# A change to a kernel

A Trainium2 kernel in raw Bass. Each change is traced through the code before it is run; then its result is given, and at the end why.

## The inputs

From the reference program:

~~~python
kernel_name = 'mk_lm_tower_d1_tok_ids2048_r4_6b1248'
_drawn_inputs = setup_inputs
def setup_inputs(seed: int=0):
    np.random.seed(seed)
    _w = jnp.asarray
    def _rec_inputs():
        import jax
        import jax.numpy as jnp
        _rk = jax.random.key(seed)
        x = jax.random.randint(jax.random.fold_in(_rk, 1), (4, 1024), 0, 168, jnp.int32)
        return x
    x = _rec_inputs()
    def _L0_tok_setup():
        import jax, jax.numpy as jnp
        import numpy as np
        NUM_SLOTS = 168
        NUM_CATS = 512
        BATCH, SEQ = (128, 200)
        key = jax.random.key(seed)
        k1, k2 = jax.random.split(key)
        inputs_hour = jax.random.randint(k1, (BATCH, SEQ), 0, NUM_SLOTS)
        catid_time_matrix = jax.random.normal(k2, (NUM_SLOTS, NUM_CATS), dtype=jnp.float32)
        return {'inputs_hour': inputs_hour, 'catid_time_matrix': catid_time_matrix}
    _L0_tok_all = _L0_tok_setup()
    _L0_tok_in = {k: v for k, v in _L0_tok_all.items() if k in ('catid_time_matrix',)}
    del _L0_tok_all
    def _L0_attn_setup():
        import jax, jax.numpy as jnp
        import numpy as np
        import math
        NUM_HEADS = 16
        key = jax.random.key(seed)
        ks = jax.random.split(key, 5)
        B, S, D = (2, 512, 512)
        scale = 1.0 / math.sqrt(D)
        return {'x': jax.random.normal(ks[0], (B, S, D), dtype=jnp.float32), 'Wq': jax.random.normal(ks[1], (D, D), dtype=jnp.float32) * scale, 'Wk': jax.random.normal(ks[2], (D, D), dtype=jnp.float32) * scale, 'Wv': jax.random.normal(ks[3], (D, D), dtype=jnp.float32) * scale, 'Wp': jax.random.normal(ks[4], (D, D), dtype=jnp.float32) * scale}
    _L0_attn_all = _L0_attn_setup()
    _L0_attn_in = {k: v for k, v in _L0_attn_all.items() if k in ('Wq', 'Wk', 'Wv', 'Wp')}
    del _L0_attn_all
    def _L0_ffn_setup():
        import jax, jax.numpy as jnp
        import numpy as np
        B, S, D_IN, D_OUT = (4, 512, 512, 512)
        EPS = 1e-10
        key = jax.random.key(seed)
        kx, kw, kb = jax.random.split(key, 3)
        x = jax.random.normal(kx, (B, S, D_IN), dtype=jnp.float32)
        weight = jax.random.normal(kw, (D_OUT, D_IN), dtype=jnp.float32) * 0.02
        bias = jax.random.normal(kb, (D_OUT,), dtype=jnp.float32) * 0.02
        return {'x': x, 'weight': weight, 'bias': bias}
    _L0_ffn_all = _L0_ffn_setup()
    _L0_ffn_in = {k: v for k, v in _L0_ffn_all.items() if k in ('weight', 'bias')}
    del _L0_ffn_all
    return {'x': x, 'L0_tok_catid_time_matrix': _L0_tok_in['catid_time_matrix'], 'L0_attn_Wq': _L0_attn_in['Wq'], 'L0_attn_Wk': _L0_attn_in['Wk'], 'L0_attn_Wv': _L0_attn_in['Wv'], 'L0_attn_Wp': _L0_attn_in['Wp'], 'L0_ffn_weight': _L0_ffn_in['weight'], 'L0_ffn_bias': _L0_ffn_in['bias']}
def setup_inputs(seed=0):
    import zlib
    import numpy as np
    out = dict(_drawn_inputs(seed))
    spreads = {}
    factors = {}
    for name, (base, spread) in spreads.items():
        noise = np.random.default_rng([zlib.crc32(name.encode()), seed]).standard_normal(out[name].shape)
        drawn = base * np.exp(spread * noise) if base else spread * noise
        out[name] = jnp.asarray(drawn.astype(out[name].dtype))
    for name, factor in factors.items():
        out[name] = (out[name] * factor).astype(out[name].dtype)
    return out
~~~

## The kernel

This version passes the check below. Parts that the changes do not touch are left out, as marked.

~~~python
from contextlib import ExitStack
import concourse.bass as bass
from concourse import mybir
ALU = mybir.AluOpType
ACT = mybir.ActivationFunctionType
AX = mybir.AxisListType
F32 = mybir.dt.float32
F16 = mybir.dt.float16
BF16 = mybir.dt.bfloat16
I32 = mybir.dt.int32
U32 = mybir.dt.uint32
ABSMAX = bass.bass_isa.ReduceOp.absmax
RADD = bass.bass_isa.ReduceOp.add
P = 128
LN_EPS = 1e-5
QUANT_EPS = 1e-10
NEG = -1e30
EXPONENT = 0x7F800000
X_SCALE = 1024.0
def lm_tower_kernel(nc, ids, table, wq_t, wk_t, wv_t, wp_t, wf_t, bias, out, probs_dram):
    B, S = ids.shape
    T, D = table.shape
    H = 16
    HD = D // H
    TB = T - P
    NT = B * S // P
    TPB = S // P
    PAIRS = NT // 2
    KC = D // P
    HG = 3
    NG = -(-H // HG)
    SLOTS = 2 * NG
    GU = H // 2
    heads = [list(range(HG * g, min(HG * g + HG, H))) for g in range(NG)]
    HB0 = HG * (NG // 2)
    V1 = HD + 1
    LT, LA = 2, 3
    O_AT, H_AT, N_AT, XT_AT, Y_AT, OUT_AT = LA + 5, LA + 7, LA + 9, LA + 10, LA + 11, LA + 13
    INV_SQRT = float(HD) ** -0.5
    ctx = ExitStack()
    with ctx:
        def sb(name, shape, dt):
            return ctx.enter_context(nc.sbuf_tensor(name, shape, dt))
        def sem(name):
            return ctx.enter_context(nc.semaphore(name))
        def pb(name):
            return ctx.enter_context(nc.psum_tensor(name, [P, 512], F32))
# ... lines 48 to 58 left out
        ident = sb("ident", [P, P], F32)
# ... lines 60 to 80 left out
        down = sb("down", [P, 2], F32)
        downs = sb("downs", [P, 2], F32)
        qs = sb("qs", [P, 2, D], F32)
        qstack = sb("qstack", [P, 2, H, 4, HD], F16)
        ks = sb("ks", [P, KC, T], F32)
        khi = sb("khi", [P, KC, T], F16)
        klo = sb("klo", [P, KC, T], F16)
# ... lines 88 to 90 left out
        v_rest = sb("v_rest", [HG * TB, NG, HG * V1], F32)
# ... lines 92 to 100 left out
        count = sb("count", [P, NT, T], F32)
        mask = sb("mask", [P, NT, T], BF16)
        NW, NWT = 3, 3
        q4 = sb("q4", [P, H, 2 * P], F16)
        gm = sb("gm", [P, 4, HG], F32)
        count_now = sb("count_now", [P, 2, T], F32)
        W = sb("W", [P, NW, HG, T], F32)
        WC = sb("WC", [P, NW, HG * T], F32)
        WT = sb("WT", [P, NWT, 4, P], F32)
# ... lines 110 to 124 left out
        sc = [pb("sc0"), pb("sc1")]
        ring = [pb("ring0"), pb("ring1")]
        av = [pb("av0"), pb("av1")]
# ... lines 128 to 131 left out
        s_probs, s_pdram, s_st0, s_var0, s_rstd0, s_lnt = (sem(n) for n in ("probs_set", "probs_stored", "st0_set", "var0_set", "rstd0_set", "lnt_set"))
        s_lntt_ps, s_lntt, s_q_ps, s_k_ps, s_v_ps = (sem(n) for n in ("lntT_psum", "lntT_set", "q_psum", "k_psum", "v_psum"))
        s_amax, s_gmax, s_kmax, s_up, s_down = (sem(n) for n in ("amax_set", "gmax_set", "kmax_set", "up_set", "down_set"))
        s_qs, s_qhi, s_qlo, s_qst = (sem(n) for n in ("qs_set", "qhi_set", "qlo_set", "qstack_set"))
        s_ks, s_khi, s_klo, s_kst = (sem(n) for n in ("ks_set", "khi_set", "klo_set", "kstack_in"))
        s_va, s_vb, s_vrest = (sem(n) for n in ("va_set", "vb_set", "vrest_in"))
        s_wps, s_wphi, s_wplo = (sem(n) for n in ("wps_set", "wphi_set", "wplo_set"))
        s_wabs, s_wsum, s_thr, s_wneg, s_wtern = (sem(n) for n in ("wabs_set", "wsum_set", "thr_set", "wneg_set", "wtern_set"))
        s_ohrow, s_ohcol, s_ohsum, s_cnt_ps, s_cnt, s_mask = (sem(n) for n in ("ohrow_set", "ohcol_set", "ohsum_set", "count_psum", "count_set", "mask_set"))
        s_ring_in, s_ring_out = sem("ring_filled"), sem("ring_evacuated")
        s_score, s_gm, s_sub, s_e, s_w = (sem(n) for n in ("scores_ready", "max_ready", "shifted", "exp_ready", "weighted"))
        s_av, s_now = sem("attended"), sem("count_now_set")
        s_rden, s_o, s_ot, s_ohi, s_olo = (sem(n) for n in ("rden_set", "o_ready", "oT_psum", "ohi_ready", "olo_ready"))
        s_h, s_h2, s_st, s_mv, s_vs, s_rstd, s_h2b = (sem(n) for n in ("h_psum", "h2_ready", "stats_ready", "meanvar_ready", "varscaled", "rstd_ready", "h2b_ready"))
# ... lines 146 to 150 left out
        def known(p):
            return p.__class__ is int
        def group_behind(p, j, lag):
            back = (j - lag) // SLOTS
            q, jj = p + back, (j - lag) % SLOTS
            if known(p) and not 0 <= q < PAIRS:
                return None
            return q, jj
        def tile_behind(p, j, at):
            if (j - at) % NG:
                return None
            d = (j - at) // NG
            q, s = p + d // 2, d % 2
            if known(p) and not 0 <= q < PAIRS:
                return None
            return q, s
        def gkey(p, j, more=0):
            return p * SLOTS + (j + more)
        def nkey(p, s, more=0):
            return p * 2 + (s + more)
        def wait(eng, s, value):
            if not known(value) or value > 0:
                eng.wait_ge(s, value)
        def units_after(j):
            g = j - NG
            if g < 0:
                return []
            done = min(HG * (g + 1), H) // 2
            return list(range(min(HG * g, H) // 2, done))
        uses = []
        for j in range(SLOTS):
            uses.append(("t", j))
            uses += [("g", u) for u in units_after(j)]
        PER_PAIR = len(uses)
        def ring_index(p, kind, i):
            if known(p) and p < 0:
                return i
            at = uses.index((kind, i))
            if known(p) and p >= PAIRS - 1:
                lost = (GU if p == PAIRS else 0) + sum(k == "g" for k, _ in uses[:at]) * (p == PAIRS - 1)
                return GU - LT + PER_PAIR * p + at - lost
            return p * PER_PAIR + (GU - LT + at)
        def ring_bank(kind, i):
            return (GU - LT + uses.index((kind, i))) % 2
        def ring_of_group(p, j):
            return ring_index(p + (j + LT) // SLOTS, "t", (j + LT) % SLOTS)
        def ring_of_unit(p, u):
            return ring_index(p - 1, "g", u)
        assert PER_PAIR % 2 == 0 and (GU - LT) % 2 == 0
        def bank_at(p, kind, i):
            if known(p):
                return ring[ring_index(p, kind, i) % 2]
            return ring[ring_bank(kind, i)]
        block = ctx.enter_context(nc.Block())
        @block.sync
        def _(sp):
            sp.dma_start(tbl[:, 0, :], table[0:P, :]).then_inc(s_tbl, 16)
# ... lines 208 to 226 left out
            for a in range(HG):
                n = len(range(a, H, HG))
                sp.dma_start(v_rest[TB * a:TB * a + TB, 0:n, V1 * a:V1 * a + V1], v_b[:, a::HG, :]).then_inc(s_vrest, 16)
            def stores(p):
                for j in range(SLOTS):
                    if (t := tile_behind(p, j, OUT_AT)) is not None:
                        q, s = t
                        sp.wait_ge(s_out, nkey(q, s, 1))
                        sp.dma_start(out_rows[bass.ds(q * (2 * P) + s * P, P), :], y[:, s, :]).then_inc(s_store[s], 16)
            stores(0)
            with sp.Fori(1, PAIRS - 1) as p:
                stores(p)
            stores(PAIRS - 1)
            stores(PAIRS)
            for s in range(2):
                sp.wait_ge(s_store[s], 16 * PAIRS)
        @block.gpsimd
        def _(pool):
# ... lines 245 to 267 left out
            def fetch_ids(q, s):
                nc.gpsimd.tensor_copy(prow_id[:, s:s + 1], ids_col[:, bass.ds(q * 2 + s, 1)]).then_inc(s_pid, 1)
# ... lines 270 to 285 left out
            pool.wait_ge(s_bias, 16)
            def body(p):
                for j in range(SLOTS):
                    if (t := group_behind(p, j, 1)) is not None:
                        q, jj = t
                        s, n = jj // NG, len(heads[jj % NG])
                        if jj % NG == 0:
                            wait(pool, s_w, gkey(q, jj, -NG) * 2)
                            nc.gpsimd.tensor_copy(count_now[:, s:s + 1, :],
                                                  count[:, bass.ds(q * 2 + s, 1), :]).then_inc(s_now, 1)
                            pool.wait_ge(s_now, nkey(q, s, 1))
                        pool.wait_ge(s_e, gkey(q, jj, 1))
                        if not known(q) or gkey(q, jj) >= NW:
                            pool.wait_ge(s_ring_in, ring_of_group(q + (jj - NW) // SLOTS, (jj - NW) % SLOTS) + 1)
                        c = count_now[:, s:s + 1, :]
                        w = W[:, jj % NW, 0:n, :]
                        wide = WC[:, jj % NW, 0:n * P].rearrange("p (a t) -> p a t", a=n)
                        rest = WC[:, jj % NW, HG * P:HG * P + n * TB].rearrange("p (a t) -> p a t", a=n)
                        nc.gpsimd.tensor_tensor(wide, w[:, :, 0:P], c[:, :, 0:P].to_broadcast([P, n, P]), ALU.mult).then_inc(s_w, 1)
                        nc.gpsimd.tensor_tensor(rest, w[:, :, P:T], c[:, :, P:T].to_broadcast([P, n, TB]), ALU.mult).then_inc(s_w, 1)
                    if (t := tile_behind(p, j, N_AT)) is not None:
                        q, s = t
                        more = not known(q) or q < PAIRS - 1
                        if more:
                            pool.wait_ge(s_h2, nkey(q, s, 1))
                            fetch_ids(q + 1, s)
                        pool.wait_ge(s_vs, nkey(q, s, 1))
                        wait(pool, s_xn, nkey(q, s, -1))
                        nc.gpsimd.tensor_tensor(rstd[:, s:s + 1], vs[:, s:s + 1], neg_half[:, 0:1],
                                                ALU.pow).then_inc(s_rstd, 1)
                        wait(pool, s_out, nkey(q, s, -1))
                        if more:
                            pool.wait_ge(s_pid, nkey(q, s, 3))
                        nc.gpsimd.tensor_tensor(h2b[:, s, :], h2[:, s, :], bias_b[:], ALU.add).then_inc(s_h2b, 1)
                        if more:
                            fetch(s)
            body(0)
            body(1)
            with pool.Fori(2, PAIRS - 1) as p:
                body(p)
            body(PAIRS - 1)
            body(PAIRS)
        @block.scalar
        def _(act):
            act.dma_start(ids_row[:], ids_flat.rearrange("(a n) -> a n", a=1).to_broadcast([P, B * S])).then_inc(s_ids_row, 16)
            act.dma_start(wq[:], wq_t.rearrange("(c p) n -> p c n", p=P)).then_inc(s_wq, 16)
# ... lines 332 to 340 left out
            for c in range(TPB):
# ... lines 342 to 347 left out
                if c == 0:
                    act.wait_ge(s_zero, 3)
                    for kc, n in ((0, P), (1, TB)):
                        act.wait_ge(s_qs, kc + 1)
                        src = qs[0:n, kc, :].rearrange("p (h d) -> p h d", h=H)
                        nc.scalar.copy(qstack[0:n, kc, :, 0, :], src).then_inc(s_qhi, 1)
                        nc.scalar.copy(qstack[0:n, kc, :, 2, :], src).then_inc(s_qst, 1)
                    act.wait_ge(s_ks, 2)
                    nc.scalar.copy(khi[:], ks[:]).then_inc(s_khi, 1)
            def evacuate_gather(u, bank):
                nc.scalar.copy(q4[:, 2 * u:2 * u + 2, :],
                               bank[:].rearrange("p (h i) -> p h i", h=2)).then_inc(s_ring_out, 1)
            for u in range(GU):
                act.wait_ge(s_ring_in, u + 1)
                evacuate_gather(u, ring[u % 2])
# ... lines 363 to 365 left out
            def body(p):
                for j in range(SLOTS):
                    if (t := group_behind(p, j, LT)) is not None:
                        q, jj = t
                        act.wait_ge(s_ring_in, ring_index(p, "t", j) + 1)
                        wait(act, s_av, gkey(q, jj, 1 - NWT))
                        bank = bank_at(p, "t", j)
                        if len(heads[jj % NG]) == HG:
                            nc.scalar.copy(WT[:, jj % NWT, 0:3, :],
                                           bank[:, 0:3 * P].rearrange("p (a i) -> p a i", a=3))
                            nc.scalar.copy(WT[0:HG * TB, jj % NWT, 3, :], bank[0:HG * TB, 3 * P:4 * P]).then_inc(s_ring_out, 1)
                        else:
                            nc.scalar.copy(WT[:, jj % NWT, 0, :], bank[:, 0:P])
                            nc.scalar.copy(WT[0:TB, jj % NWT, 3, :], bank[0:TB, 3 * P:4 * P]).then_inc(s_ring_out, 1)
                    if not known(p) or p < PAIRS - 1:
                        for u in units_after(j):
                            act.wait_ge(s_ring_in, ring_index(p, "g", u) + 1)
                            evacuate_gather(u, bank_at(p, "g", u))
                    if (t := tile_behind(p, j, O_AT + 1)) is not None:
                        q, s = t
                        act.wait_ge(s_ot, nkey(q, s, 1))
                        wait(act, s_h, nkey(q, s, -1))
                        nc.scalar.copy(o_hi[:, s], tl[s][:].rearrange("p (c i) -> p c i", c=KC)).then_inc(s_ohi, 1)
                    if (t := tile_behind(p, j, XT_AT)) is not None:
                        q, s = t
                        act.wait_ge(s_xt, nkey(q, s, 1))
                        wait(act, s_y, nkey(q, s, -1))
                        nc.scalar.copy(x_hi[:, s], tl[s][:].rearrange("p (c i) -> p c i", c=KC)).then_inc(s_xhi, 1)
                    if (t := group_behind(p, j, 0)) is not None:
                        n = len(heads[j % NG])
                        act.wait_ge(s_sub, gkey(p, j, 1))
                        w = W[:, j % NW, 0:n, :]
                        nc.scalar.activation(w, w, ACT.Exp, scale=down[:, 0:1]).then_inc(s_e, 1)
            body(0)
            body(1)
            with act.Fori(2, PAIRS - 1) as p:
                body(p)
            body(PAIRS - 1)
            body(PAIRS)
        @block.vector
        def _(dve):
            dve.wait_ge(s_tbl, 32)
            for c, n in ((0, P), (1, TB)):
# ... lines 409 to 479 left out
            for kc, n in ((0, P), (1, TB)):
                dve.wait_ge(s_qs, kc + 1)
                dve.wait_ge(s_qhi, kc + 1)
                nc.vector.tensor_tensor(qstack[0:n, kc, :, 1, :], qs[0:n, kc, :].rearrange("p (h d) -> p h d", h=H),
                                        qstack[0:n, kc, :, 0, :], ALU.subtract).then_inc(s_qlo, 1)
                dve.wait_ge(s_qlo, kc + 1)
                nc.vector.tensor_copy(qstack[0:n, kc, :, 3, :], qstack[0:n, kc, :, 1, :]).then_inc(s_qst, 1)
            dve.wait_ge(s_khi, 1)
            dve.wait_ge(s_ks, 2)
            nc.vector.tensor_tensor(klo[:], ks[:], khi[:], ALU.subtract).then_inc(s_klo, 1)
# ... lines 490 to 521 left out
            dve.wait_ge(s_down, 1)
            def body(p):
                for j in range(SLOTS):
                    if group_behind(p, j, 0) is not None:
                        n = len(heads[j % NG])
                        dve.wait_ge(s_score, gkey(p, j, 1))
                        bank = sc[j % 2][:, 0:n * T].rearrange("p (a t) -> p a t", a=n)
                        nc.vector.tensor_reduce(gm[:, j % 4, 0:n], bank, AX.X, ALU.max).then_inc(s_gm, 1)
                        dve.wait_ge(s_gm, gkey(p, j, 1))
                        wait(dve, s_w, gkey(p, j, 1 - NW) * 2)
                        nc.vector.tensor_tensor(W[:, j % NW, 0:n, :], bank,
                                                gm[:, j % 4, 0:n].unsqueeze(2).to_broadcast([P, n, T]),
                                                ALU.subtract).then_inc(s_sub, 1)
                    if (t := tile_behind(p, j, O_AT)) is not None:
                        q, s = t
                        dve.wait_ge(s_av, gkey(q, NG * s + NG - 1, 1))
# ... lines 538 to 544 left out
                            nc.vector.tensor_tensor(
                                o32[:, s, HD * h0:HD * h1].rearrange("p (h d) -> p h d", d=HD), a[:, :, 0:HD],
                                rden[:, s, h0:h1].unsqueeze(2).to_broadcast([P, h1 - h0, HD]), ALU.mult).then_inc(s_o, 1)
                    if (t := tile_behind(p, j, O_AT + 1)) is not None:
                        q, s = t
                        dve.wait_ge(s_ohi, nkey(q, s, 1))
                        wait(dve, s_h, nkey(q, s, -1))
# ... lines 552 to 572 left out
                        wait(dve, s_xt, nkey(q, s, -1))
                        nc.vector.tensor_scalar(xn[:, s, :], h2[:, s, :], mv[:, s, 0:1], rstd[:, s:s + 1],
                                                ALU.subtract, ALU.mult).then_inc(s_xn, 1)
                    if (t := tile_behind(p, j, Y_AT)) is not None:
                        q, s = t
                        dve.wait_ge(s_xhi, nkey(q, s, 1))
                        wait(dve, s_y, nkey(q, s, -1))
# ... lines 580 to 585 left out
                        wait(dve, s_store[s], q * 16)
                        nc.vector.scalar_tensor_tensor(out=y[:, s, :], in0=tl[s][:], scalar=thr[:, 3:4],
                                                       in1=h2b[:, s, :], op0=ALU.mult, op1=ALU.add).then_inc(s_out, 1)
            body(0)
            body(1)
            with dve.Fori(2, PAIRS - 1) as p:
                body(p)
            body(PAIRS - 1)
            body(PAIRS)
        @block.tensor
        def _(pe):
            pe.wait_ge(s_const, 10)
            pe.wait_ge(s_lnt, 2)
# ... lines 599 to 631 left out
                                              start=False, stop=True)
                    mm.then_inc(s_cnt_ps, 1)
            def gather(pair, u, bank):
                for a in range(2):
                    for kc in range(2):
                        rhs = oh_row[:, kc, bass.ds(pair * (2 * P), 2 * P)]
                        mm = nc.tensor.matmul(bank[:, a * 2 * P:(a + 1) * 2 * P],
                                              qstack[:, kc, 2 * u + a, :, :].rearrange("p r d -> p (r d)"), rhs,
                                              start=(kc == 0), stop=(kc == 1))
                mm.then_inc(s_ring_in, 1)
            pe.wait_ge(s_ohrow, 2)
            pe.wait_ge(s_qst, 4)
            pe.wait_ge(s_qhi, 2)
            pe.wait_ge(s_zero, 3)
            pe.wait_ge(s_va, 2)
# ... lines 647 to 653 left out
            def scores(p, j):
                s, g = j // NG, j % NG
                n = len(heads[g])
                pe.wait_ge(s_ring_out, ring_of_unit(p, heads[g][-1] // 2) + 1)
                wait(pe, s_sub, gkey(p, j, -1))
                m = mask[:, bass.ds(p * 2 + s, 1), :].to_broadcast([P, n, T])
                nc.tensor.matmul(sc[j % 2][:, 0:n * T], ident16[:], m, start=True, stop=False, skip_group_check=True)
                for a, h in enumerate(heads[g]):
# ... lines 662 to 664 left out
            def transposes(p, j):
                q, jj = group_behind(p, j, LT)
                n = len(heads[jj % NG])
                e = ring_index(p, "t", j)
                pe.wait_ge(s_ring_out, e - 1)
                pe.wait_ge(s_w, gkey(q, jj, 1) * 2)
                bank, w = bank_at(p, "t", j), WC[:, jj % NW, :]
                for a in range(n):
                    nc.tensor.transpose(bank[:, a * P:a * P + P], w[:, a * P:a * P + P], ident[:])
                nc.tensor.transpose(bank[0:n * TB, 3 * P:4 * P], w[:, HG * P:HG * P + n * TB], ident[:]).then_inc(s_ring_in, 1)
            def attend(q, jj):
                s, g = jj // NG, jj % NG
                n = len(heads[g])
                pe.wait_ge(s_ring_out, ring_of_group(q, jj) + 1)
                if g == 0:
                    wait(pe, s_o, nkey(q, s) * 2)
                b = 0 if heads[g][0] < HB0 else 1
                first = heads[g][0] in (0, HB0)
                for a, h in enumerate(heads[g]):
                    at = V1 * (h - HB0 * b)
                    nc.tensor.matmul(av[b][:, at:at + V1], WT[:, jj % NWT, a, :], v_a[:, h, :],
                                     start=(first and a == 0), stop=False, skip_group_check=True)
                at = V1 * (heads[g][0] - HB0 * b)
                nc.tensor.matmul(av[b][:, at:at + n * V1], WT[0:n * TB, jj % NWT, 3, :], v_rest[0:n * TB, g, 0:n * V1],
                                 start=False, stop=(g in (NG // 2 - 1, NG - 1)), skip_group_check=True).then_inc(s_av, 1)
            def turn(src, s):
                for c in range(KC):
                    mm = nc.tensor.transpose(tl[s][:, c * P:c * P + P], src[:, s, c * P:c * P + P], ident[:])
                return mm
# ... lines 694 to 699 left out
            def body(p):
                for j in range(SLOTS):
                    if group_behind(p, j, 0) is not None:
                        scores(p, j)
                    if group_behind(p, j, LT) is not None:
                        transposes(p, j)
                    if not known(p) or p < PAIRS - 1:
                        for u in units_after(j):
                            pe.wait_ge(s_ring_out, ring_index(p, "g", u) - 1)
                            gather(p + 1, u, bank_at(p, "g", u))
                    if (t := group_behind(p, j, LA)) is not None:
                        attend(*t)
                    if (t := tile_behind(p, j, O_AT + 1)) is not None:
                        q, s = t
                        pe.wait_ge(s_o, nkey(q, s) * 2 + 2)
                        wait(pe, s_out, nkey(q, s, -1))
                        turn(o32, s).then_inc(s_ot, 1)
                    if (t := tile_behind(p, j, H_AT)) is not None:
                        q, s = t
                        pe.wait_ge(s_olo, nkey(q, s, 1))
                        if known(p) and p == 0:
                            pe.wait_ge(s_wplo, 1)
                        project(s, (0, 1))
                    if (t := tile_behind(p, j, H_AT + 1)) is not None:
                        q, s = t
                        project(s, (2, 3)).then_inc(s_h, 1)
                    if (t := tile_behind(p, j, XT_AT)) is not None:
                        q, s = t
                        pe.wait_ge(s_xn, nkey(q, s, 1))
                        turn(xn, s).then_inc(s_xt, 1)
                    if (t := tile_behind(p, j, Y_AT + 1)) is not None:
                        q, s = t
                        pe.wait_ge(s_xlo, nkey(q, s, 1))
                        if known(p) and p <= 1:
                            pe.wait_ge(s_wtern, 1)
                        for c in range(KC):
                            nc.tensor.matmul(tl[s][:], x_hi[:, s, c, :], wtern[:, c, :], start=(c == 0), stop=False)
                            mm = nc.tensor.matmul(tl[s][:], x_lo[:, s, c, :], wtern[:, c, :], start=False,
                                                  stop=(c == KC - 1))
                        mm.then_inc(s_y, 1)
            body(0)
            body(1)
            with pe.Fori(2, PAIRS - 1) as p:
                body(p)
            body(PAIRS - 1)
            body(PAIRS)
def kernel(x, L0_tok_catid_time_matrix, L0_attn_Wq, L0_attn_Wk, L0_attn_Wv, L0_attn_Wp, L0_ffn_weight, L0_ffn_bias):
    import numpy as np
    import concourse.bacc as bacc
    from concourse.bass_utils import run_bass_kernel_spmd
# ... lines 750 to 760 left out
    args = [nc.dram_tensor(n, a.shape, mybir.dt.from_np(a.dtype), kind="ExternalInput").ap() for n, a in arrays.items()]
    shape = (*arrays["ids"].shape, arrays["table"].shape[1])
    out = nc.dram_tensor("out", shape, F32, kind="ExternalOutput").ap()
    scratch = nc.dram_tensor("probs_by_id", arrays["table"].shape, F32, kind="Internal").ap()
# ... lines 765 to 768 left out
~~~

## The check

Each version is built for the chip and then run in the instruction-level simulator with its race detector on. The run must end, and the outputs must be finite and agree with the reference within bounds. A version can fail by a data race, a semaphore race, a deadlock, NaN or inf, wrong values, a read of memory that it has not written, or a refusal by the build. The simulator fills memory that was never written with NaN and refuses most reads of bytes that still belong to an earlier tile.

## Change 1, to the kernel above

~~~diff
--- before.py
+++ after.py
@@ -30,12 +30,16 @@
     HG = 3
     NG = -(-H // HG)
     SLOTS = 2 * NG
-    GU = H // 2
+    UH = 4
+    GU = H // UH
     heads = [list(range(HG * g, min(HG * g + HG, H))) for g in range(NG)]
     HB0 = HG * (NG // 2)
     V1 = HD + 1
-    LT, LA = 2, 3
-    O_AT, H_AT, N_AT, XT_AT, Y_AT, OUT_AT = LA + 5, LA + 7, LA + 9, LA + 10, LA + 11, LA + 13
+    LW, LT, LA = 1, 3, 4
+    O_AT = LA + NG
+    OT_AT, H_AT, N_AT, XT_AT, XL_AT, Y_AT, OUT_AT = O_AT + 1, O_AT + 2, O_AT + 4, O_AT + 5, O_AT + 6, O_AT + 7, O_AT + 8
+    BY_DVE = (2,)
+    PEELED = 3
     INV_SQRT = float(HD) ** -0.5
     ctx = ExitStack()
     with ctx:
@@ -81,7 +85,7 @@
         down = sb("down", [P, 2], F32)
         downs = sb("downs", [P, 2], F32)
         qs = sb("qs", [P, 2, D], F32)
-        qstack = sb("qstack", [P, 2, H, 4, HD], F16)
+        qstack = sb("qstack", [P, 2, H, 2, HD], F16)
         ks = sb("ks", [P, KC, T], F32)
         khi = sb("khi", [P, KC, T], F16)
         klo = sb("klo", [P, KC, T], F16)
@@ -101,8 +105,10 @@
         count = sb("count", [P, NT, T], F32)
         mask = sb("mask", [P, NT, T], BF16)
         NW, NWT = 3, 3
+        qx = sb("qx", [P, GU, 2, 2 * P], F16)
         q4 = sb("q4", [P, H, 2 * P], F16)
         gm = sb("gm", [P, 4, HG], F32)
+        nb = sb("nb", [P, 4, HG], F32)
         count_now = sb("count_now", [P, 2, T], F32)
         W = sb("W", [P, NW, HG, T], F32)
         WC = sb("WC", [P, NW, HG * T], F32)
@@ -132,14 +138,16 @@
         s_probs, s_pdram, s_st0, s_var0, s_rstd0, s_lnt = (sem(n) for n in ("probs_set", "probs_stored", "st0_set", "var0_set", "rstd0_set", "lnt_set"))
         s_lntt_ps, s_lntt, s_q_ps, s_k_ps, s_v_ps = (sem(n) for n in ("lntT_psum", "lntT_set", "q_psum", "k_psum", "v_psum"))
         s_amax, s_gmax, s_kmax, s_up, s_down = (sem(n) for n in ("amax_set", "gmax_set", "kmax_set", "up_set", "down_set"))
-        s_qs, s_qhi, s_qlo, s_qst = (sem(n) for n in ("qs_set", "qhi_set", "qlo_set", "qstack_set"))
+        s_qs, s_qhi, s_qlo = (sem(n) for n in ("qs_set", "qhi_set", "qlo_set"))
         s_ks, s_khi, s_klo, s_kst = (sem(n) for n in ("ks_set", "khi_set", "klo_set", "kstack_in"))
         s_va, s_vb, s_vrest = (sem(n) for n in ("va_set", "vb_set", "vrest_in"))
         s_wps, s_wphi, s_wplo = (sem(n) for n in ("wps_set", "wphi_set", "wplo_set"))
         s_wabs, s_wsum, s_thr, s_wneg, s_wtern = (sem(n) for n in ("wabs_set", "wsum_set", "thr_set", "wneg_set", "wtern_set"))
         s_ohrow, s_ohcol, s_ohsum, s_cnt_ps, s_cnt, s_mask = (sem(n) for n in ("ohrow_set", "ohcol_set", "ohsum_set", "count_psum", "count_set", "mask_set"))
         s_ring_in, s_ring_out = sem("ring_filled"), sem("ring_evacuated")
-        s_score, s_gm, s_sub, s_e, s_w = (sem(n) for n in ("scores_ready", "max_ready", "shifted", "exp_ready", "weighted"))
+        s_score, s_gm, s_nb, s_e = (sem(n) for n in ("scores_ready", "max_ready", "shift_ready", "exp_ready"))
+        s_wpool, s_wdve = sem("weighted_by_pool"), sem("weighted_by_dve")
+        s_q4 = [sem(f"q4_in{u}") for u in range(GU)]
         s_av, s_now = sem("attended"), sem("count_now_set")
         s_rden, s_o, s_ot, s_ohi, s_olo = (sem(n) for n in ("rden_set", "o_ready", "oT_psum", "ohi_ready", "olo_ready"))
         s_h, s_h2, s_st, s_mv, s_vs, s_rstd, s_h2b = (sem(n) for n in ("h_psum", "h2_ready", "stats_ready", "meanvar_ready", "varscaled", "rstd_ready", "h2b_ready"))
@@ -172,11 +180,16 @@
             if not known(value) or value > 0:
                 eng.wait_ge(s, value)
         def units_after(j):
-            g = j - NG
-            if g < 0:
-                return []
-            done = min(HG * (g + 1), H) // 2
-            return list(range(min(HG * g, H) // 2, done))
+            return [u for u in range(GU) if (UH * u + UH - 1) // HG == j - NG]
+        def by_dve(jj):
+            return jj % NG in BY_DVE
+        DVE_SLOTS = [jj for jj in range(SLOTS) if by_dve(jj)]
+        POOL_SLOTS = [jj for jj in range(SLOTS) if not by_dve(jj)]
+        def wait_weighted(eng, q, jj):
+            if by_dve(jj):
+                eng.wait_ge(s_wdve, (q * len(DVE_SLOTS) + (DVE_SLOTS.index(jj) + 1)) * 2)
+            else:
+                eng.wait_ge(s_wpool, (q * len(POOL_SLOTS) + (POOL_SLOTS.index(jj) + 1)) * 2)
         uses = []
         for j in range(SLOTS):
             uses.append(("t", j))
@@ -194,13 +207,21 @@
             return (GU - LT + uses.index((kind, i))) % 2
         def ring_of_group(p, j):
             return ring_index(p + (j + LT) // SLOTS, "t", (j + LT) % SLOTS)
-        def ring_of_unit(p, u):
-            return ring_index(p - 1, "g", u)
-        assert PER_PAIR % 2 == 0 and (GU - LT) % 2 == 0
+        assert PER_PAIR % 2 == 0
         def bank_at(p, kind, i):
             if known(p):
                 return ring[ring_index(p, kind, i) % 2]
             return ring[ring_bank(kind, i)]
+        def weight(eng, ops, q, jj, c, done):
+            n = len(heads[jj % NG])
+            eng.wait_ge(s_e, gkey(q, jj, 1))
+            if not known(q) or gkey(q, jj) >= NW:
+                eng.wait_ge(s_ring_in, ring_of_group(q + (jj - NW) // SLOTS, (jj - NW) % SLOTS) + 1)
+            w = W[:, jj % NW, 0:n, :]
+            wide = WC[:, jj % NW, 0:n * P].rearrange("p (a t) -> p a t", a=n)
+            rest = WC[:, jj % NW, n * P:n * T].rearrange("p (a t) -> p a t", a=n)
+            ops.tensor_tensor(wide, w[:, :, 0:P], c[:, :, 0:P].to_broadcast([P, n, P]), ALU.mult).then_inc(done, 1)
+            ops.tensor_tensor(rest, w[:, :, P:T], c[:, :, P:T].to_broadcast([P, n, TB]), ALU.mult).then_inc(done, 1)
         block = ctx.enter_context(nc.Block())
         @block.sync
         def _(sp):
@@ -227,17 +248,31 @@
             for a in range(HG):
                 n = len(range(a, H, HG))
                 sp.dma_start(v_rest[TB * a:TB * a + TB, 0:n, V1 * a:V1 * a + V1], v_b[:, a::HG, :]).then_inc(s_vrest, 16)
-            def stores(p):
+            def spread(p, u):
+                for odd in range(2):
+                    for half in range(2):
+                        sp.dma_start(q4[64 * half:64 * half + 64, UH * u + odd:UH * u + UH:2, :],
+                                     qx[64 * odd:64 * odd + 64, u, :, :]).then_inc(s_q4[u], 16)
+            for u in range(GU):
+                sp.wait_ge(s_ring_out, u + 1)
+                spread(0, u)
+            def body(p):
                 for j in range(SLOTS):
+                    if not known(p) or p < PAIRS - 1:
+                        for u in units_after(j):
+                            sp.wait_ge(s_ring_out, ring_index(p, "g", u) + 1)
+                            spread(p, u)
                     if (t := tile_behind(p, j, OUT_AT)) is not None:
                         q, s = t
                         sp.wait_ge(s_out, nkey(q, s, 1))
                         sp.dma_start(out_rows[bass.ds(q * (2 * P) + s * P, P), :], y[:, s, :]).then_inc(s_store[s], 16)
-            stores(0)
-            with sp.Fori(1, PAIRS - 1) as p:
-                stores(p)
-            stores(PAIRS - 1)
-            stores(PAIRS)
+            for p in range(PEELED):
+                body(p)
+            with sp.Fori(PEELED, PAIRS - 1) as p:
+                body(p)
+            body(PAIRS - 1)
+            body(PAIRS)
+            body(PAIRS + 1)
             for s in range(2):
                 sp.wait_ge(s_store[s], 16 * PAIRS)
         @block.gpsimd
@@ -286,23 +321,11 @@
             pool.wait_ge(s_bias, 16)
             def body(p):
                 for j in range(SLOTS):
-                    if (t := group_behind(p, j, 1)) is not None:
+                    if (t := group_behind(p, j, LW)) is not None and not by_dve(j - LW):
                         q, jj = t
-                        s, n = jj // NG, len(heads[jj % NG])
                         if jj % NG == 0:
-                            wait(pool, s_w, gkey(q, jj, -NG) * 2)
-                            nc.gpsimd.tensor_copy(count_now[:, s:s + 1, :],
-                                                  count[:, bass.ds(q * 2 + s, 1), :]).then_inc(s_now, 1)
-                            pool.wait_ge(s_now, nkey(q, s, 1))
-                        pool.wait_ge(s_e, gkey(q, jj, 1))
-                        if not known(q) or gkey(q, jj) >= NW:
-                            pool.wait_ge(s_ring_in, ring_of_group(q + (jj - NW) // SLOTS, (jj - NW) % SLOTS) + 1)
-                        c = count_now[:, s:s + 1, :]
-                        w = W[:, jj % NW, 0:n, :]
-                        wide = WC[:, jj % NW, 0:n * P].rearrange("p (a t) -> p a t", a=n)
-                        rest = WC[:, jj % NW, HG * P:HG * P + n * TB].rearrange("p (a t) -> p a t", a=n)
-                        nc.gpsimd.tensor_tensor(wide, w[:, :, 0:P], c[:, :, 0:P].to_broadcast([P, n, P]), ALU.mult).then_inc(s_w, 1)
-                        nc.gpsimd.tensor_tensor(rest, w[:, :, P:T], c[:, :, P:T].to_broadcast([P, n, TB]), ALU.mult).then_inc(s_w, 1)
+                            pool.wait_ge(s_now, nkey(q, jj // NG, 1))
+                        weight(pool, nc.gpsimd, q, jj, count_now[:, jj // NG:jj // NG + 1, :], s_wpool)
                     if (t := tile_behind(p, j, N_AT)) is not None:
                         q, s = t
                         more = not known(q) or q < PAIRS - 1
@@ -319,12 +342,13 @@
                         nc.gpsimd.tensor_tensor(h2b[:, s, :], h2[:, s, :], bias_b[:], ALU.add).then_inc(s_h2b, 1)
                         if more:
                             fetch(s)
-            body(0)
-            body(1)
-            with pool.Fori(2, PAIRS - 1) as p:
+            for p in range(PEELED):
+                body(p)
+            with pool.Fori(PEELED, PAIRS - 1) as p:
                 body(p)
             body(PAIRS - 1)
             body(PAIRS)
+            body(PAIRS + 1)
         @block.scalar
         def _(act):
             act.dma_start(ids_row[:], ids_flat.rearrange("(a n) -> a n", a=1).to_broadcast([P, B * S])).then_inc(s_ids_row, 16)
@@ -351,12 +375,10 @@
                         act.wait_ge(s_qs, kc + 1)
                         src = qs[0:n, kc, :].rearrange("p (h d) -> p h d", h=H)
                         nc.scalar.copy(qstack[0:n, kc, :, 0, :], src).then_inc(s_qhi, 1)
-                        nc.scalar.copy(qstack[0:n, kc, :, 2, :], src).then_inc(s_qst, 1)
                     act.wait_ge(s_ks, 2)
                     nc.scalar.copy(khi[:], ks[:]).then_inc(s_khi, 1)
             def evacuate_gather(u, bank):
-                nc.scalar.copy(q4[:, 2 * u:2 * u + 2, :],
-                               bank[:].rearrange("p (h i) -> p h i", h=2)).then_inc(s_ring_out, 1)
+                nc.scalar.copy(qx[:, u, :, :], bank[:].rearrange("p (v i) -> p v i", v=2)).then_inc(s_ring_out, 1)
             for u in range(GU):
                 act.wait_ge(s_ring_in, u + 1)
                 evacuate_gather(u, ring[u % 2])
@@ -369,19 +391,15 @@
                         q, jj = t
                         act.wait_ge(s_ring_in, ring_index(p, "t", j) + 1)
                         wait(act, s_av, gkey(q, jj, 1 - NWT))
-                        bank = bank_at(p, "t", j)
-                        if len(heads[jj % NG]) == HG:
-                            nc.scalar.copy(WT[:, jj % NWT, 0:3, :],
-                                           bank[:, 0:3 * P].rearrange("p (a i) -> p a i", a=3))
-                            nc.scalar.copy(WT[0:HG * TB, jj % NWT, 3, :], bank[0:HG * TB, 3 * P:4 * P]).then_inc(s_ring_out, 1)
-                        else:
-                            nc.scalar.copy(WT[:, jj % NWT, 0, :], bank[:, 0:P])
-                            nc.scalar.copy(WT[0:TB, jj % NWT, 3, :], bank[0:TB, 3 * P:4 * P]).then_inc(s_ring_out, 1)
+                        used = (HG + 1 if len(heads[jj % NG]) == HG else 2) * P
+                        nc.scalar.copy(WT[:, jj % NWT, 0:used // P, :], bank_at(p, "t", j)[:, 0:used].rearrange(
+                            "p (a i) -> p a i", i=P)).then_inc(s_ring_out, 1)
                     if not known(p) or p < PAIRS - 1:
                         for u in units_after(j):
                             act.wait_ge(s_ring_in, ring_index(p, "g", u) + 1)
+                            act.wait_ge(s_q4[u], p * 64 + 64)
                             evacuate_gather(u, bank_at(p, "g", u))
-                    if (t := tile_behind(p, j, O_AT + 1)) is not None:
+                    if (t := tile_behind(p, j, OT_AT)) is not None:
                         q, s = t
                         act.wait_ge(s_ot, nkey(q, s, 1))
                         wait(act, s_h, nkey(q, s, -1))
@@ -391,17 +409,22 @@
                         act.wait_ge(s_xt, nkey(q, s, 1))
                         wait(act, s_y, nkey(q, s, -1))
                         nc.scalar.copy(x_hi[:, s], tl[s][:].rearrange("p (c i) -> p c i", c=KC)).then_inc(s_xhi, 1)
-                    if (t := group_behind(p, j, 0)) is not None:
+                    if group_behind(p, j, 0) is not None:
                         n = len(heads[j % NG])
-                        act.wait_ge(s_sub, gkey(p, j, 1))
-                        w = W[:, j % NW, 0:n, :]
-                        nc.scalar.activation(w, w, ACT.Exp, scale=down[:, 0:1]).then_inc(s_e, 1)
-            body(0)
-            body(1)
-            with act.Fori(2, PAIRS - 1) as p:
+                        act.wait_ge(s_nb, gkey(p, j, 1))
+                        if not known(p) or gkey(p, j) >= NW:
+                            wait_weighted(act, p + (j - NW) // SLOTS, (j - NW) % SLOTS)
+                        for a in range(n):
+                            ex = nc.scalar.activation(W[:, j % NW, a, :], sc[j % 2][:, a * T:a * T + T], ACT.Exp,
+                                                      bias=nb[:, j % 4, a:a + 1], scale=down[:, 0:1])
+                        ex.then_inc(s_e, 1)
+            for p in range(PEELED):
+                body(p)
+            with act.Fori(PEELED, PAIRS - 1) as p:
                 body(p)
             body(PAIRS - 1)
             body(PAIRS)
+            body(PAIRS + 1)
         @block.vector
         def _(dve):
             dve.wait_ge(s_tbl, 32)
@@ -482,8 +505,6 @@
                 dve.wait_ge(s_qhi, kc + 1)
                 nc.vector.tensor_tensor(qstack[0:n, kc, :, 1, :], qs[0:n, kc, :].rearrange("p (h d) -> p h d", h=H),
                                         qstack[0:n, kc, :, 0, :], ALU.subtract).then_inc(s_qlo, 1)
-                dve.wait_ge(s_qlo, kc + 1)
-                nc.vector.tensor_copy(qstack[0:n, kc, :, 3, :], qstack[0:n, kc, :, 1, :]).then_inc(s_qst, 1)
             dve.wait_ge(s_khi, 1)
             dve.wait_ge(s_ks, 2)
             nc.vector.tensor_tensor(klo[:], ks[:], khi[:], ALU.subtract).then_inc(s_klo, 1)
@@ -522,16 +543,6 @@
             dve.wait_ge(s_down, 1)
             def body(p):
                 for j in range(SLOTS):
-                    if group_behind(p, j, 0) is not None:
-                        n = len(heads[j % NG])
-                        dve.wait_ge(s_score, gkey(p, j, 1))
-                        bank = sc[j % 2][:, 0:n * T].rearrange("p (a t) -> p a t", a=n)
-                        nc.vector.tensor_reduce(gm[:, j % 4, 0:n], bank, AX.X, ALU.max).then_inc(s_gm, 1)
-                        dve.wait_ge(s_gm, gkey(p, j, 1))
-                        wait(dve, s_w, gkey(p, j, 1 - NW) * 2)
-                        nc.vector.tensor_tensor(W[:, j % NW, 0:n, :], bank,
-                                                gm[:, j % 4, 0:n].unsqueeze(2).to_broadcast([P, n, T]),
-                                                ALU.subtract).then_inc(s_sub, 1)
                     if (t := tile_behind(p, j, O_AT)) is not None:
                         q, s = t
                         dve.wait_ge(s_av, gkey(q, NG * s + NG - 1, 1))
@@ -545,7 +556,7 @@
                             nc.vector.tensor_tensor(
                                 o32[:, s, HD * h0:HD * h1].rearrange("p (h d) -> p h d", d=HD), a[:, :, 0:HD],
                                 rden[:, s, h0:h1].unsqueeze(2).to_broadcast([P, h1 - h0, HD]), ALU.mult).then_inc(s_o, 1)
-                    if (t := tile_behind(p, j, O_AT + 1)) is not None:
+                    if (t := tile_behind(p, j, OT_AT)) is not None:
                         q, s = t
                         dve.wait_ge(s_ohi, nkey(q, s, 1))
                         wait(dve, s_h, nkey(q, s, -1))
@@ -573,7 +584,7 @@
                         wait(dve, s_xt, nkey(q, s, -1))
                         nc.vector.tensor_scalar(xn[:, s, :], h2[:, s, :], mv[:, s, 0:1], rstd[:, s:s + 1],
                                                 ALU.subtract, ALU.mult).then_inc(s_xn, 1)
-                    if (t := tile_behind(p, j, Y_AT)) is not None:
+                    if (t := tile_behind(p, j, XL_AT)) is not None:
                         q, s = t
                         dve.wait_ge(s_xhi, nkey(q, s, 1))
                         wait(dve, s_y, nkey(q, s, -1))
@@ -586,12 +597,31 @@
                         wait(dve, s_store[s], q * 16)
                         nc.vector.scalar_tensor_tensor(out=y[:, s, :], in0=tl[s][:], scalar=thr[:, 3:4],
                                                        in1=h2b[:, s, :], op0=ALU.mult, op1=ALU.add).then_inc(s_out, 1)
-            body(0)
-            body(1)
-            with dve.Fori(2, PAIRS - 1) as p:
+                    if group_behind(p, j, 0) is not None:
+                        n = len(heads[j % NG])
+                        dve.wait_ge(s_score, gkey(p, j, 1))
+                        nc.vector.tensor_reduce(gm[:, j % 4, 0:n], sc[j % 2][:, 0:n * T].rearrange("p (a t) -> p a t", a=n),
+                                                AX.X, ALU.max, negate=True).then_inc(s_gm, 1)
+                        dve.wait_ge(s_gm, gkey(p, j, 1))
+                        wait(dve, s_e, gkey(p, j, -3))
+                        nc.vector.tensor_scalar(nb[:, j % 4, 0:n], gm[:, j % 4, 0:n], down[:, 0:1], None,
+                                                ALU.mult).then_inc(s_nb, 1)
+                    if j % NG == 0 and group_behind(p, j, 0) is not None:
+                        if not known(p) or p > 0:
+                            q, jj = p - 1, j + NG - 1
+                            wait_weighted(dve, q, jj)
+                        nc.vector.tensor_copy(count_now[:, j // NG:j // NG + 1, :],
+                                              count[:, bass.ds(p * 2 + j // NG, 1), :]).then_inc(s_now, 1)
+                    if (t := group_behind(p, j, LW)) is not None and by_dve(j - LW):
+                        q, jj = t
+                        weight(dve, nc.vector, q, jj, count[:, bass.ds(q * 2 + jj // NG, 1), :], s_wdve)
+            for p in range(PEELED):
+                body(p)
+            with dve.Fori(PEELED, PAIRS - 1) as p:
                 body(p)
             body(PAIRS - 1)
             body(PAIRS)
+            body(PAIRS + 1)
         @block.tensor
         def _(pe):
             pe.wait_ge(s_const, 10)
@@ -632,15 +662,15 @@
                                               start=False, stop=True)
                     mm.then_inc(s_cnt_ps, 1)
             def gather(pair, u, bank):
-                for a in range(2):
+                for v in range(UH // 2):
                     for kc in range(2):
                         rhs = oh_row[:, kc, bass.ds(pair * (2 * P), 2 * P)]
-                        mm = nc.tensor.matmul(bank[:, a * 2 * P:(a + 1) * 2 * P],
-                                              qstack[:, kc, 2 * u + a, :, :].rearrange("p r d -> p (r d)"), rhs,
-                                              start=(kc == 0), stop=(kc == 1))
+                        mm = nc.tensor.matmul(bank[:, v * 2 * P:(v + 1) * 2 * P],
+                                              qstack[:, kc, UH * u + 2 * v:UH * u + 2 * v + 2, :, :].rearrange(
+                                                  "p h r d -> p (h r d)"), rhs, start=(kc == 0), stop=(kc == 1))
                 mm.then_inc(s_ring_in, 1)
             pe.wait_ge(s_ohrow, 2)
-            pe.wait_ge(s_qst, 4)
+            pe.wait_ge(s_qlo, 2)
             pe.wait_ge(s_qhi, 2)
             pe.wait_ge(s_zero, 3)
             pe.wait_ge(s_va, 2)
@@ -654,8 +684,9 @@
             def scores(p, j):
                 s, g = j // NG, j % NG
                 n = len(heads[g])
-                pe.wait_ge(s_ring_out, ring_of_unit(p, heads[g][-1] // 2) + 1)
-                wait(pe, s_sub, gkey(p, j, -1))
+                for u in sorted({heads[g][0] // UH, heads[g][-1] // UH}):
+                    pe.wait_ge(s_q4[u], p * 64 + 64)
+                wait(pe, s_e, gkey(p, j, -1))
                 m = mask[:, bass.ds(p * 2 + s, 1), :].to_broadcast([P, n, T])
                 nc.tensor.matmul(sc[j % 2][:, 0:n * T], ident16[:], m, start=True, stop=False, skip_group_check=True)
                 for a, h in enumerate(heads[g]):
@@ -667,11 +698,11 @@
                 n = len(heads[jj % NG])
                 e = ring_index(p, "t", j)
                 pe.wait_ge(s_ring_out, e - 1)
-                pe.wait_ge(s_w, gkey(q, jj, 1) * 2)
+                wait_weighted(pe, q, jj)
                 bank, w = bank_at(p, "t", j), WC[:, jj % NW, :]
                 for a in range(n):
                     nc.tensor.transpose(bank[:, a * P:a * P + P], w[:, a * P:a * P + P], ident[:])
-                nc.tensor.transpose(bank[0:n * TB, 3 * P:4 * P], w[:, HG * P:HG * P + n * TB], ident[:]).then_inc(s_ring_in, 1)
+                nc.tensor.transpose(bank[0:n * TB, n * P:n * P + P], w[:, n * P:n * T], ident[:]).then_inc(s_ring_in, 1)
             def attend(q, jj):
                 s, g = jj // NG, jj % NG
                 n = len(heads[g])
@@ -685,7 +716,7 @@
                     nc.tensor.matmul(av[b][:, at:at + V1], WT[:, jj % NWT, a, :], v_a[:, h, :],
                                      start=(first and a == 0), stop=False, skip_group_check=True)
                 at = V1 * (heads[g][0] - HB0 * b)
-                nc.tensor.matmul(av[b][:, at:at + n * V1], WT[0:n * TB, jj % NWT, 3, :], v_rest[0:n * TB, g, 0:n * V1],
+                nc.tensor.matmul(av[b][:, at:at + n * V1], WT[0:n * TB, jj % NWT, n, :], v_rest[0:n * TB, g, 0:n * V1],
                                  start=False, stop=(g in (NG // 2 - 1, NG - 1)), skip_group_check=True).then_inc(s_av, 1)
             def turn(src, s):
                 for c in range(KC):
@@ -709,7 +740,7 @@
                             gather(p + 1, u, bank_at(p, "g", u))
                     if (t := group_behind(p, j, LA)) is not None:
                         attend(*t)
-                    if (t := tile_behind(p, j, O_AT + 1)) is not None:
+                    if (t := tile_behind(p, j, OT_AT)) is not None:
                         q, s = t
                         pe.wait_ge(s_o, nkey(q, s) * 2 + 2)
                         wait(pe, s_out, nkey(q, s, -1))
@@ -717,7 +748,7 @@
                     if (t := tile_behind(p, j, H_AT)) is not None:
                         q, s = t
                         pe.wait_ge(s_olo, nkey(q, s, 1))
-                        if known(p) and p == 0:
+                        if known(q) and q == 0:
                             pe.wait_ge(s_wplo, 1)
                         project(s, (0, 1))
                     if (t := tile_behind(p, j, H_AT + 1)) is not None:
@@ -727,22 +758,23 @@
                         q, s = t
                         pe.wait_ge(s_xn, nkey(q, s, 1))
                         turn(xn, s).then_inc(s_xt, 1)
-                    if (t := tile_behind(p, j, Y_AT + 1)) is not None:
+                    if (t := tile_behind(p, j, Y_AT)) is not None:
                         q, s = t
                         pe.wait_ge(s_xlo, nkey(q, s, 1))
-                        if known(p) and p <= 1:
+                        if known(q) and q == 0:
                             pe.wait_ge(s_wtern, 1)
                         for c in range(KC):
                             nc.tensor.matmul(tl[s][:], x_hi[:, s, c, :], wtern[:, c, :], start=(c == 0), stop=False)
                             mm = nc.tensor.matmul(tl[s][:], x_lo[:, s, c, :], wtern[:, c, :], start=False,
                                                   stop=(c == KC - 1))
                         mm.then_inc(s_y, 1)
-            body(0)
-            body(1)
-            with pe.Fori(2, PAIRS - 1) as p:
+            for p in range(PEELED):
+                body(p)
+            with pe.Fori(PEELED, PAIRS - 1) as p:
                 body(p)
             body(PAIRS - 1)
             body(PAIRS)
+            body(PAIRS + 1)
 def kernel(x, L0_tok_catid_time_matrix, L0_attn_Wq, L0_attn_Wk, L0_attn_Wv, L0_attn_Wp, L0_ffn_weight, L0_ffn_bias):
     import numpy as np
     import concourse.bacc as bacc
~~~

### Trace

1. The diff in order.
   - Constants: UH=4, GU=4, LW/LT/LA=1/3/4. O_AT..OUT_AT become 10, 11, 12, 14, 15, 16, 17, 18. BY_DVE=(2,), PEELED=3.
   - Buffers: qstack loses two copies; qx and nb are new.
   - Semaphores: s_qst, s_sub and s_w go; s_nb, s_wpool, s_wdve and s_q4[0..3] come.
   - Helpers: units_after, by_dve, wait_weighted, weight; ring_of_unit goes.
   - SP: spread DMAs qx to q4. Pool: weights the slots outside BY_DVE, no count_now copy.
   - ACT: evacuates gathers to qx, one WT copy, Exp straight from sc with bias nb.
   - DVE: negated max, nb, count_now, weights slots 2 and 8.
   - PE: four-head gather, new waits in scores, trailing block at n*P. All engines: one more tail body.

2. Sizes: T=168, TB=40, NG=6, SLOTS=12, PAIRS=16. qx costs 4·2·256·2 = 4096 bytes per partition, and qstack shrinks from 2·16·4·32·2 = 8192 to 4096. nb adds 48 bytes before padding. The full total cannot be formed, but growth is negligible.

3. Ring numbering. `units_after` gives u=0 at j=7 (3//3=1), u=1 at 8, u=2 at 9, u=3 at 11. uses has 16 entries: t0..t7, g0, t8, g1, t9, g2, t10, t11, g3.
   - First loop use t3 at p=0: 0+1+3 = 4, right after four initial gathers. Middle p=5, g0: 80+1+8 = 89.
   - p=15, t11: 241+14-3 = 252; p=16, t0: 257+0-4 = 253, consecutive.
   - Does dropping `(GU - LT) % 2 == 0` break the bank choice? `ring_bank` includes GU-LT, so its parity equals that of the index. It holds.

4. Does the dynamic loop ever use the index of a peeled pair? weight asks for group gk-3, whose transpose sits in the pair of gk; attend asks for slot j-1. Neither exceeds p ≤ 14, so the missing `lost` term is not needed.

5. Gather layout. The stationary is heads 4u+2v and +1, each [hi 32, lo 32], so 128 columns. The even head lands on partitions 0-63, the odd on 64-127, in columns v·256.
   - spread sends `qx[64 * odd:64 * odd + 64, u, :, :]`, shape [64,2,256], to `q4[64 * half:64 * half + 64, UH * u + odd:UH * u + UH:2, :]`, also [64,2,256].
   - Head 4u+2v+odd therefore receives hi, lo, hi, lo, which is the old row order. The values match.
   - Zeroing of the unused kc=1 partitions is in omitted lines, under the same name and s_zero.

6. Can a spread overwrite q4 while scores still read it? For u=0 (heads 0-3, groups 0 and 1) the last reader is scores(p,7), issued before gather(p+1,0). The Trainium skill's TensorE page states that MATMULs start and complete in order, so the gather's s_ring_in follows those reads; ACT then raises s_ring_out, and SP waits `ring_index(p, "g", u) + 1`. For u=3 the last reader is scores(p,11), in the same slot as g3. Closed.

7. Can ACT overwrite qx under a DMA? It waits `act.wait_ge(s_q4[u], p * 64 + 64)`. Pair p's four DMAs bring s_q4[u] to 64(p+1). At p=0 this is 64, from the initial spread; at p=14 it is 960. The Trainium skill's DMA page warns about partial counts when DMAs share a semaphore. Here every wait is for the full sum, and the next four cannot start before that wait has passed. scores waits the same value for each unit its heads touch, two units at most. Closed.

8. Exp path. DVE reduces sc[j%2] into gm as -max, waits s_gm, multiplies by down, raises s_nb. ACT computes exp(down·x + nb), algebraically the old value; masked entries near -1e30·down still give 0.
   - nb slot reuse: `gkey(p, j, -3)` means groups through gk-4 have been read, exactly the previous user of slot j%4.
   - sc reuse: `wait(pe, s_e, gkey(p, j, -1))` means group gk-2 is exponentiated, and its reduction precedes that through s_nb. No two engines meet in a bank.
   - s_e rides on the last of n activations; the ScalarE queue is strict FIFO per the Trainium skill's PSUM page.

9. W and WC. ACT reuses W[j%3] after wait_weighted of gk-3. For j=5 that is slot 2: s_wdve ≥ (2p+1)·2. For j=0 it is slot 9 of p-1, pool index 7: ((p-1)·10+8)·2. DVE_SLOTS=[2,8] has two increments each, so counts agree. WC waits for the s_ring_in of the transposes of gk-3, whichever engine wrote it before. Ordered.

10. Trailing block. For n=1 the rest lies in WC 128:168, is transposed to bank[0:40,128:256] and read as WT[0:40,·,1]. For n=3 it stays at 384.
   - The one copy now also reads partitions 120-127 (or 40-127) of the last block, which the transposes do not write. Are those bytes unwritten?
   - Each gather writes 128 partitions × 512 columns, and initial gathers 0..3 fill both ring banks. Those bytes are stale but finite, and attend reads only 0:n*TB. Closed by the initial gathers.

11. count_now. DVE copies at j=0 and 6 after the pool slots 5 and 11 of p-1, so the last reader is done; s_now reaches 2p+s+1, matching pool's wait. DVE's direct read of count relies on setup lines partly left out; the printed lines do not contradict its being set before the loop.

12. Deadlock? DVE j=3 weights slot 2: it needs ACT's Exp from j=2 and transposes t2 from PE j=2, both earlier. Pool at j=2 needs Exp 1 and t1.
   - PE j=10 attends slot 6 and waits for o of tile 0, produced by DVE j=10 ahead of its reduce, needing s_av from PE j=9.
   - DVE j=11 waits s_ohi before reduce 11; ACT does o_hi before Exp 11, and PE's turn needs only s_o from j=10. XT, XL, Y and OUT go around j=3, 4, 5, 6 likewise.
   - SP's store at j=6 comes before its spread at j=7, needing DVE's s_out at j=6. No cycle appears.

13. Tail and peel. OUT at j=0 gives q=p-2, s=1: p=2 yields tile 0's second half, p=17 yields q=15. The peeled bodies 0-2 cover every negative q; the dynamic loop starts with q=1. Waits for wplo and wtern now go by q==0, met in p=1. Each store total reaches 16·16.

14. Operands: DVE and ACT read PSUM legally, Pool only SBUF; PE transposes write one bank of fp32. negate=True and a pointer bias are plain forms.

15. The riskiest new access is the qx/q4 hand-off by DMA, closed by `act.wait_ge(s_q4[u], p * 64 + 64)` and the in-order gather. What remains is hidden setup, chiefly count's readiness for DVE. The forecast is a pass.

Verdict before the run: it passes the check (chance of passing: 82 in 100).

### Result

The version passed the check.

## Why change 1 passed

A near version deadlocked:

~~~text
DeadlockException: Deadlock detected!
simulate(): machine quiescent with 5 timeline(s) still parked — deadlock:
  The program has branches, so an instruction said to be still to come may never run.
  Core 0: SP is stuck at I-4059 (UnconditionalBranch, just after kernel.py:268): stored1 (Sem190) is 240 and must be >= 256. Everything found on this core that adds to it has run; SP I-243 (DMACopy, kernel.py:268) is the last in program order.
[cut]
~~~

From that version to this one:

~~~diff
--- before.py
+++ after.py
@@ -273,4 +273,5 @@
             body(PAIRS - 1)
             body(PAIRS)
+            body(PAIRS + 1)
             for s in range(2):
                 sp.wait_ge(s_store[s], 16 * PAIRS)
@@ -348,4 +349,5 @@
             body(PAIRS - 1)
             body(PAIRS)
+            body(PAIRS + 1)
         @block.scalar
         def _(act):
@@ -423,4 +425,5 @@
             body(PAIRS - 1)
             body(PAIRS)
+            body(PAIRS + 1)
         @block.vector
         def _(dve):
@@ -619,4 +622,5 @@
             body(PAIRS - 1)
             body(PAIRS)
+            body(PAIRS + 1)
         @block.tensor
         def _(pe):
@@ -771,4 +775,5 @@
             body(PAIRS - 1)
             body(PAIRS)
+            body(PAIRS + 1)
 def kernel(x, L0_tok_catid_time_matrix, L0_attn_Wq, L0_attn_Wk, L0_attn_Wv, L0_attn_Wp, L0_ffn_weight, L0_ffn_bias):
     import numpy as np
~~~

The change lengthens the pipeline: `OUT_AT` becomes `O_AT + 8`, that is 18, with `SLOTS` 12 and `NG` 6.

In `tile_behind`, j=6 gives d=-2, so q=p-1 and s=0. At j=0 d=-3, so q=p-2 and s=1. With `PAIRS` 16, the second tile of pair 15 is therefore stored at p=17. The added `body(PAIRS + 1)` is the only body that reaches it. In the kernel before the change `OUT_AT` was 16, which gives j=4 and j=10, both q=p-1, so `body(PAIRS)` was enough.

The near version lacks that line. Its s=1 stores run for q=0 to 14, 15 stores of 16, so `s_store[1]` stops at 240, while `sp.wait_ge(s_store[s], 16 * PAIRS)` asks 256. The message says exactly this: `stored1 (Sem190) is 240 and must be >= 256`, with every increment found already run. SP needs the extra body to issue the store. DVE likely needs it to raise `s_out` to 32 (the guard of its `y` write is left out).

The deciding rule comes from the code: the bodies run must cover the largest lag, and the final waits count every store.

On a chip. No chip run of this version is shown, and a pass in the simulator leaves that open.

The trace in hindsight. Step 13 decided it: `p=17 yields q=15` and store totals of 16·16 = 256, both right.

Its words "tile 0's second half" are false: s=1 is the second 128-row tile of pair 0.

Step 4 asks about a peeled pair and answers only the upper end: at p=3, j=0 `attend` uses slot 11 of pair 2, where the index formula is the same.

Step 8 takes completion of the earlier activations from "strict FIFO", which orders the queue; the pass found no race there in the simulator. Step 12's "needs only s_o from j=10" is false: the turn also waits `wait(pe, s_out, nkey(q, s, -1))`, at j=11 for the first tile of the pair before, which DVE likely finishes at j=6, so no cycle follows. Step 11 rests on left-out setup of `count`, and step 14 calls `negate=True` "plain" by guess; the pass settles both for the build and simulator.

To carry over. When a change raises the stage lags of a software pipeline with hand-written tail bodies, work out the pair and tile of the last stage in the last body, and compare the semaphore total it reaches with the final wait.
